# Layer norm, causal linear attention and a quantised Hadamard feed-forward layer

A Trainium2 kernel in raw Bass, and a series of changes to it. Each change is traced through the code, then its result is given.

Tokens are handled in groups of four 128-token tiles, and `over_groups` runs each engine's `step` once per group. The tensor engine forms the projections, transposes, scores and output products in PSUM. The scalar and vector engines drain those banks, build the feature maps, invert the denominators in `den`, quantise the Hadamard branch and divide, while GPSIMD does the layer-norm power, the low parts of the feature maps and of `y_sb`, and the residual. Sync loads inputs, stacks the query and key parts, and sends the inverted denominators through `den_rows` into `den_inv`. Each engine's instructions are issued in program order, and all ordering between engines rests on counted semaphores; inside `step` their thresholds grow with the group index `i` and, where tiles are counted, the tile index.

## The inputs

The reference program's inputs, by name, type and shape:

~~~text
L0_attn_x: float32 [8, 2048, 512]
L0_attn_Wq: float32 [512, 512]
L0_attn_Wk: float32 [512, 512]
L0_attn_Wv: float32 [512, 512]
L0_attn_Wp: float32 [512, 512]
L0_attn_bp: float32 [512]
L0_ffn_weight: float32 [512, 512]
~~~

## The kernel

This version passes the check below. Parts that the changes do not touch are left out, as marked.

~~~python
from contextlib import ExitStack
import concourse.bass as bass
from concourse import mybir
ALU = mybir.AluOpType
ACT = mybir.ActivationFunctionType
AXIS = mybir.AxisListType
ISA_MAX = bass.bass_isa.ReduceOp.max
F32 = mybir.dt.float32
F16 = mybir.dt.float16
U32 = mybir.dt.uint32
P = 128
E = 512
HEAD_DIM = 32
KC = E // P
HPB = P // HEAD_DIM
CHUNK = 128
STACK = 3 * HEAD_DIM
STACK_DMAS = 3 * HPB
TILES = 4
GROUP = TILES * CHUNK
LN_EPS = 1e-5
DEN_EPS = 1e-6
Q_MAX = 7.0
ABS_MIN = 1e-5
X_SCALE = 1024.0
W_SCALE = 256.0
V_SCALE = 2.0 ** -13
ROUND_LOW = 1536.0
ROUND = 1.5 * 2.0 ** 23 + 0x6600
HAD = float(1.0 / E ** 0.5)
def layer_kernel(nc, x, w_q, w_k, w_v, w_p, b_p, w_ffn, had128, out):
# ... lines 32 to 36 left out
    with ExitStack() as ctx:
        def sb(name, shape, dt):
            return ctx.enter_context(nc.sbuf_tensor(name, shape, dt))
        def sem(name):
            return ctx.enter_context(nc.semaphore(name))
# ... lines 42 to 97 left out
        DEN_REP = HEAD_DIM // HPB
        den = sb("den", [P, GROUP], F32)
        den_rows = nc.dram_tensor("den_rows", (KC * HPB, GROUP), F32, kind="Internal").ap()
# ... lines 101 to 121 left out
        def bank(name):
            return ctx.enter_context(nc.psum_tensor(name, [P, E], F32))
# ... lines 124 to 174 left out
        ylo_ready = sem("ylo_ready")
        qt_full = sem("qt_full")
        qt_ready = sem("qt_ready")
        ffn_full = sem("ffn_full")
        ffn_drained = sem("ffn_drained")
# ... lines 180 to 184 left out
        def wait(eng, semaphore, count):
            if not (isinstance(count, int) and count <= 0):
                eng.wait_ge(semaphore, count)
        def over_groups(eng, step):
            step(0, True, groups == 1)
            if groups > 2:
                with eng.Fori(1, groups - 1) as i:
                    step(i, False, False)
            if groups > 1:
                step(groups - 1, False, True)
        def cols(j):
            return slice(j * CHUNK, (j + 1) * CHUNK)
        block = ctx.enter_context(nc.Block())
        @block.sync
        def _(sp):
            for i, w in enumerate((w_q, w_k, w_v, w_p)):
                sp.dma_start(raw[i], w.rearrange("(c p) e -> p c e", p=P)).then_inc(w_loaded[i], 16)
            sp.dma_start(raw_ffn, w_ffn.rearrange("(c p) e -> p c e", p=P)).then_inc(w_loaded[4], 16)
            sp.dma_start(signs[:, 0, :], had128).then_inc(signs_loaded, 16)
            sp.dma_start(bp_row[:], b_p.rearrange("(a e) -> a e", a=1).broadcast_to([P, E])).then_inc(bp_loaded, 16)
            sp.dma_start(x_in[:], xg[0]).then_inc(x_loaded, 16)
            def store(i):
                sp.wait_ge(o_ready, TILES * (i + 1))
                sp.dma_start(og[bass.ds(i, 1)].rearrange("a p t e -> p (a t) e"), xb[:]).then_inc(o_stored, 16)
            def step(i, first, last):
                def stack_parts(stack, stacked, part, ready, slots):
                    sp.wait_ge(ready, KC * (i + 1))
                    for slot in slots:
                        for h in range(HPB):
                            sp.dma_start(stack[slot * HEAD_DIM:(slot + 1) * HEAD_DIM, :, h, :],
                                         part[h * HEAD_DIM:(h + 1) * HEAD_DIM, :, :]).then_inc(stacked, 16)
                wait(sp, a_full, TILES * KC * i)
                stack_parts(q_stack, q_stacked, q_hi, qhi_ready, (0, 1))
                stack_parts(q_stack, q_stacked, q_lo, qlo_ready, (2,))
                if not first:
                    store(i - 1)
                stack_parts(k_stack, k_stacked, k_hi, khi_ready, (0, 2))
                stack_parts(k_stack, k_stacked, k_lo, klo_ready, (1,))
                wait(sp, inv_loaded, 16 * HPB * i)
                sp.wait_ge(inv_ready, i + 1)
                sp.dma_start(den_rows, den[0:P:DEN_REP, :]).then_inc(inv_stored, 16)
                sp.wait_ge(inv_stored, 16 * (i + 1))
                for h in range(HPB):
                    sp.dma_start(den_inv[h * HEAD_DIM:(h + 1) * HEAD_DIM, :, :],
                                 den_rows[h:KC * HPB:HPB, :].unsqueeze(0).broadcast_to([HEAD_DIM, KC, GROUP])
                                 ).then_inc(inv_loaded, 16)
                if not last:
                    sp.wait_ge(xn_ready, TILES * (i + 1))
                    sp.wait_ge(xb_ready, TILES * (i + 1))
                    sp.dma_start(x_in[:], xg[bass.ds(i + 1, 1)].rearrange("a p t e -> p (a t) e")
                                 ).then_inc(x_loaded, 16)
            over_groups(sp, step)
            store(groups - 1)
            sp.wait_ge(o_stored, 16 * groups)
        @block.gpsimd
        def _(pool):
# ... lines 241 to 246 left out
            for h in range(HPB):
                rows = slice(h * HEAD_DIM, (h + 1) * HEAD_DIM)
                pool.wait_ge(const_pool, 5 + h)
                pool.memset(head_block[rows, rows], 1.0).then_inc(const_pool, 1)
# ... lines 251 to 255 left out
            pool.wait_ge(const_pool, 7 + HPB)
            pool.tensor_copy(ident16[:], ident[:]).then_inc(const_pool, 1)
            pool.wait_ge(w_abs_done, 4)
            pool.partition_all_reduce(w_pow[:], w_abs[:], P, ISA_MAX).then_inc(w_max_done, 1)
            def layer_norm_rstd(i):
                pool.wait_ge(ln_stats, 10 * (i + 1))
                wait(pool, xn_ready, TILES * i)
                pool.tensor_tensor(rstd[:], var_eps[:], minus_half[:], ALU.pow).then_inc(ln_rstd, 1)
                pool.wait_ge(ln_rstd, 2 * i + 1)
                pool.tensor_tensor(shift[:], mean_neg[:], rstd[:], ALU.mult).then_inc(ln_rstd, 1)
            def residual(i):
                pool.wait_ge(x_loaded, 16 * (i + 1))
                for t in range(TILES):
                    pool.tensor_tensor(xb[:, t, :], x_in[:, t, :], bp_row[:], ALU.add).then_inc(xb_ready, 1)
            def add_residual(i, t):
                pool.wait_ge(both_ready, TILES * i + t + 1)
                pool.tensor_tensor(xb[:, t, :], both[:, 0, :], xb[:, t, :], ALU.add).then_inc(o_ready, 1)
            layer_norm_rstd(0)
            pool.wait_ge(bp_loaded, 16)
            pool.wait_ge(wsr_done, 1)
            def step(i, first, last):
                for phi, hi, lo, hi_ready, lo_ready in ((phi_q, q_hi, q_lo, qhi_ready, qlo_ready),
                                                        (phi_k, k_hi, k_lo, khi_ready, klo_ready)):
# ... lines 279 to 288 left out
                def y_low(j):
                    pool.wait_ge(yhi_ready, TILES * i + j + 1)
                    wait(pool, wp_full, TILES * i + j - 1)
                    pool.tensor_tensor(y_lo[:, j % 2, :], y_sb[:, 0, :], y_hi[:, j % 2, :],
                                       ALU.subtract).then_inc(ylo_ready, 1)
# ... lines 294 to 313 left out
        def _(act):
# ... lines 315 to 329 left out
            act.wait_ge(wsr_full, 1)
            act.activation(ws_row[:], ps_y[1][:], ACT.Copy).then_inc(wsr_done, 1)
            def high_part(i, t):
                act.wait_ge(xt_full, TILES * i + t + 1)
                wait(act, u_full, TILES * i)
                act.activation(xt_hi[:, :, cols(t)], ps_t[t % 2][:].rearrange("p (c n) -> p c n", c=KC),
                               ACT.Copy, scale=X_SCALE).then_inc(xhi_ready, 1)
            def layer_norm_apply(i, t):
                if t == 0:
                    act.wait_ge(ln_rstd, 2 * (i + 1))
                    wait(act, q_stacked, STACK_DMAS * 16 * i)
                act.activation(xn[:, t, :], x_in[:, t, :], ACT.Identity, scale=rstd[:, t:t + 1],
                               bias=shift[:, t:t + 1]).then_inc(xn_ready, 1)
            for t in range(TILES):
                layer_norm_apply(0, t)
            for t in range(TILES):
                high_part(0, t)
            def step(i, first, last):
                def phi_high(w, m):
                    ready, hi, hi_ready = ((q_ready, q_hi, qhi_ready), (k_ready, k_hi, khi_ready))[w]
                    phi = (phi_q, phi_k)[w]
                    if w == 1 and m == 0:
                        wait(act, k_stacked, STACK_DMAS * 16 * i)
                    act.wait_ge(ready, KC * i + m + 1)
                    act.activation(hi[:, m, :], phi[:, m, :], ACT.Copy).then_inc(hi_ready, 1)
                for w, (full, parts, ready) in enumerate(((q_full, q_parts, q_ready), (k_full, k_parts, k_ready))):
                    for m in range(KC):
                        act.wait_ge(full, KC * i + m + 1)
                        if w == 1 and m < 2:
                            act.wait_ge(q_ready, KC * i + m + 3)
                        elif w == 1 or m >= 2:
                            act.wait_ge(ready, KC * i + m - 1)
                        else:
                            wait(act, k_ready, KC * i + m - 1)
                        act.activation(phi_e[:, m % 2, :], ps_p[m % 2][:], ACT.Relu,
                                       scale=g_neg[:, w:w + 1]).then_inc(parts, 1)
                        act.activation(phi_z[:, m % 2, :], ps_p[m % 2][:], ACT.Identity,
                                       scale=g_qk[:, w:w + 1], bias=phi_scale[:, w:w + 1]).then_inc(parts, 1)
                        act.wait_ge(parts, 3 * (KC * i + m) + 1)
                        act.activation(phi_e[:, m % 2, :], phi_e[:, m % 2, :], ACT.Exp,
                                       scale=-1.0).then_inc(parts, 1)
                        if w == 1 and m == 0:
                            phi_high(0, KC - 1)
                        elif m:
                            phi_high(w, m - 1)
                def keys_by_token(j):
                    act.wait_ge(kt_full, TILES * i + j + 1)
                    wait(act, kv_full, TILES * i + j - 1)
                    act.activation(k_tok[:, j % 2, :], ps_t[0][:], ACT.Copy).then_inc(ktok_ready, 1)
                wait(act, y_full, TILES * i)
                for t in range(TILES):
                    act.wait_ge(v_full, TILES * i + t + 1)
                    act.activation(v_tok[:, t, :], ps_p[0][:], ACT.Copy, scale=V_SCALE).then_inc(v_ready, 1)
                    if t == 0:
                        phi_high(1, KC - 1)
                    if t == TILES - 1:
                        keys_by_token(0)
                    act.wait_ge(u_full, TILES * i + t + 1)
                    wait(act, u_sums, 2 * (TILES * i + t))
                    act.activation(u_half[:], ps_p[1][:, E // 2:], ACT.Copy).then_inc(u_half_ready, 1)
                    if t == 1:
                        act.wait_ge(den_full, i + 1)
                        wait(act, inv_stored, 16 * i)
                        act.activation(den[:], ps_y[1][:], ACT.Identity, bias=eps_scaled[:, 0:1]).then_inc(den_ready, 1)
                def y_high(j):
                    act.wait_ge(y_ready, TILES * i + j + 1)
                    wait(act, wp_full, TILES * i + j - 1)
                    act.activation(y_hi[:, j % 2, :], y_sb[:, 0, :], ACT.Copy).then_inc(yhi_ready, 1)
                for j in range(TILES):
                    if j:
                        keys_by_token(j)
                    if j == TILES - 1 and not last:
                        for t in range(TILES - 1):
                            layer_norm_apply(i + 1, t)
                    act.wait_ge(qt_full, TILES * i + j + 1)
                    wait(act, ffn_full, TILES * i + j - 1)
                    act.activation(qt[:, j % 2, :], ps_t1_f16, ACT.Copy, bias=-ROUND_LOW).then_inc(qt_ready, 1)
                    if j == TILES - 1 and not last:
                        high_part(i + 1, 0)
                        layer_norm_apply(i + 1, TILES - 1)
                        high_part(i + 1, 1)
                    act.wait_ge(ffn_full, TILES * i + j + 1)
                    act.wait_ge(u_small, 5 * (TILES * i + j + 1))
                    wait(act, both_ready, TILES * i + j - 1)
                    act.activation(ffn[:, j % 2, :], ps_o[:], ACT.Copy,
                                   scale=tok_scale[:, j:j + 1]).then_inc(ffn_drained, 1)
                    if j:
                        y_high(j - 1)
                if not last:
                    for t in range(2, TILES):
                        high_part(i + 1, t)
                y_high(TILES - 1)
            over_groups(act, step)
        @block.vector
        def _(dve):
            dve.memset(s_sum[:], 0.0).then_inc(const_dve, 1)
            for i in range(4):
# ... lines 427 to 452 left out
            dve.wait_ge(w_scales, 2)
            dve.reciprocal(w_abs[:], w_pow[:]).then_inc(w_scales, 1)
            dve.wait_ge(w_scales, 3)
            dve.tensor_scalar(w_inv[:], w_abs[:], W_SCALE, None, ALU.mult).then_inc(w_scales, 1)
# ... lines 457 to 461 left out
            dve.tensor_tensor(g_out[:], g_out[:], w_pow[:, 3:4], ALU.mult).then_inc(w_scales, 1)
            dve.reciprocal(g_qk[:], phi_scale[:]).then_inc(w_scales, 1)
            dve.wait_ge(w_scales, 9)
            dve.tensor_scalar(phi_scale[:], g_qk[:], 16.0, None, ALU.mult).then_inc(w_scales, 1)
            dve.wait_ge(w_scales, 10)
            dve.scalar_tensor_tensor(out=g_qk[:], in0=w_pow[:, 0:2], scalar=1.0 / (W_SCALE * X_SCALE),
                                     in1=phi_scale[:], op0=ALU.mult, op1=ALU.mult).then_inc(w_scales, 1)
            dve.scalar_tensor_tensor(out=eps_scaled[:], in0=phi_scale[:, 0:1], scalar=DEN_EPS,
                                     in1=phi_scale[:, 1:2], op0=ALU.mult, op1=ALU.mult).then_inc(w_scales, 1)
            dve.wait_ge(w_scales, 12)
            n = 0
            for w, (hi, lo) in enumerate(((wq_hi, wq_lo), (wk_hi, wk_lo), (wv_hi, wv_lo), (wp_hi, wp_lo))):
                for k in range(KC):
# ... lines 475 to 477 left out
                    n += 1
            def layer_norm_stats(i, t):
                if t == 0:
                    dve.wait_ge(x_loaded, 16 * (i + 1))
                dve.bn_stats(stats[:, t, :], x_in[:, t, :]).then_inc(ln_stats, 1)
            def layer_norm_variance(i):
                for t in range(TILES):
                    dve.bn_aggr(mv[:, t, :], stats[:, t, :]).then_inc(ln_stats, 1)
                dve.wait_ge(ln_stats, 10 * i + 2 * TILES)
                wait(dve, ln_rstd, 2 * i)
                dve.tensor_scalar(var_eps[:], mv[:, :, 1], LN_EPS, None, ALU.add).then_inc(ln_stats, 1)
                dve.tensor_scalar(mean_neg[:], mv[:, :, 0], -1.0, None, ALU.mult).then_inc(ln_stats, 1)
            def add_projections(i, t):
                dve.wait_ge(wp_full, TILES * i + t + 1)
                dve.wait_ge(ffn_ready, TILES * i + t + 1)
                wait(dve, o_ready, TILES * i + t)
                dve.scalar_tensor_tensor(out=both[:, 0, :], in0=ps_o[:], scalar=g_out[:, 0:1],
                                         in1=ffn[:, t % 2, :], op0=ALU.mult, op1=ALU.add).then_inc(both_ready, 1)
            def low_part(i, t):
                dve.wait_ge(xhi_ready, TILES * i + t + 1)
                dve.scalar_tensor_tensor(out=xt_lo[:, :, cols(t)], in0=ps_t[t % 2][:].rearrange("p (c n) -> p c n", c=KC),
                                         scalar=X_SCALE, in1=xt_hi[:, :, cols(t)],
                                         op0=ALU.mult, op1=ALU.subtract).then_inc(xlo_ready, 1)
            for t in range(TILES):
                layer_norm_stats(0, t)
            dve.wait_ge(ln_stats, TILES)
            dve.memset(z_carry[:], 0.0).then_inc(const_dve, 1)
            layer_norm_variance(0)
            for t in range(TILES):
                low_part(0, t)
            def step(i, first, last):
                wait(dve, s_ready, 5 * i)
                dve.tensor_scalar(s_sum[:], s_sum[:], carry_on[:, bass.ds(i, 1)], None, ALU.mult).then_inc(s_ready, 1)
                source = z_carry if first else z_last
                dve.tensor_scalar(z_carry[:], source[:], carry_on[:, bass.ds(i, 1)], None, ALU.mult).then_inc(zc_ready, 1)
                wait(dve, y_full, TILES * i)
                for w, (phi, parts, ready) in enumerate(((phi_q, q_parts, q_ready), (phi_k, k_parts, k_ready))):
                    for m in range(KC):
                        dve.wait_ge(parts, 3 * (KC * i + m + 1))
                        dve.scalar_tensor_tensor(out=phi[:, m, :], in0=phi_e[:, m % 2, :], scalar=phi_scale[:, w:w + 1],
                                                 in1=phi_z[:, m % 2, :], op0=ALU.mult, op1=ALU.max).then_inc(ready, 1)
                        if w == 1:
                            if m == 0:
                                dve.wait_ge(zc_ready, 5 * i + 1)
                                wait(dve, y_ready, TILES * i)
                            dve.wait_ge(k_ready, KC * i + m + 1)
                            dve.tensor_tensor_scan(z_cum[:, m, :], phi_k[:, m, :], phi_k[:, m, :], z_carry[:, m:m + 1],
                                                   ALU.add, ALU.bypass).then_inc(z_ready, 1)
                            dve.wait_ge(z_ready, KC * i + m + 1)
                            dve.tensor_copy(z_last[:, m:m + 1], z_cum[:, m, GROUP - 1:]).then_inc(zc_ready, 1)
                            dve.wait_ge(zc_ready, 5 * i + m + 2)
                            dve.tensor_tensor(qz[:, m, :], z_cum[:, m, :], phi_q[:, m, :], ALU.mult).then_inc(qz_ready, 1)
                        if w == 0 and m == 3 and not first:
                            add_projections(i - 1, TILES - 1)
                def butterfly(t):
                    dve.wait_ge(u_half_ready, TILES * i + t + 1)
                    dve.tensor_tensor(u_round[:, t, 0:E // 2], ps_p[1][:, 0:E // 2], u_half[:], ALU.add).then_inc(u_sums, 1)
                    dve.tensor_tensor(u_round[:, t, E // 2:], ps_p[1][:, 0:E // 2], u_half[:],
                                      ALU.subtract).then_inc(u_sums, 1)
                def quantise(t):
                    at = TILES * i + t
                    dve.wait_ge(u_sums, 2 * (at + 1))
                    dve.tensor_reduce(u_abs[:, t:t + 1], u_round[:, t, :], AXIS.X, ALU.max,
                                      apply_absolute_value=True).then_inc(u_small, 1)
                    dve.wait_ge(u_small, 5 * at + 1)
                    dve.tensor_scalar(u_max[:, t:t + 1], u_abs[:, t:t + 1], HAD / X_SCALE, ABS_MIN,
                                      ALU.mult, ALU.max).then_inc(u_small, 1)
                    dve.wait_ge(u_small, 5 * at + 2)
                    dve.reciprocal(u_inv[:, t:t + 1], u_max[:, t:t + 1]).then_inc(u_small, 1)
                    dve.wait_ge(u_small, 5 * at + 3)
                    dve.tensor_scalar(u_mul[:, t:t + 1], u_inv[:, t:t + 1], Q_MAX * HAD / X_SCALE, None,
                                      ALU.mult).then_inc(u_small, 1)
                    dve.tensor_scalar(tok_scale[:, t:t + 1], u_max[:, t:t + 1], 1.0 / Q_MAX, None,
                                      ALU.mult).then_inc(u_small, 1)
                    dve.wait_ge(u_small, 5 * at + 5)
                    dve.tensor_scalar(u_round[:, t, :], u_round[:, t, :], u_mul[:, t:t + 1], ROUND,
                                      ALU.mult, ALU.add).then_inc(u_ready, 1)
                wait(dve, qt_full, TILES * i)
                for t in range(TILES):
                    butterfly(t)
                    if t < 2:
                        quantise(t)
                    if t == 1:
                        dve.wait_ge(den_ready, i + 1)
                        dve.reciprocal(den[:], den[:]).then_inc(inv_ready, 1)
                def mask_scores(j, m):
                    dve.wait_ge(a_full, KC * (TILES * i + j) + m + 1)
                    if m == 0:
                        wait(dve, y_full, TILES * i + j)
                    dve.tensor_tensor(a_sb[:, m, :].rearrange("p (h n) -> p h n", h=HPB),
                                      ps_p[m % 2][:].rearrange("p (h n) -> p h n", h=HPB),
                                      causal[:, :].unsqueeze(1).broadcast_to([P, HPB, CHUNK]),
                                      ALU.mult).then_inc(a_ready, 1)
                def divide(j):
                    dve.wait_ge(y_full, TILES * i + j + 1)
                    if j == 0:
                        dve.wait_ge(inv_loaded, 16 * HPB * (i + 1))
                    wait(dve, ylo_ready, TILES * i + j)
                    dve.tensor_tensor(y_sb[:, 0, :].rearrange("p (c n) -> p c n", c=KC),
                                      ps_y[j % 2][:].rearrange("p (c n) -> p c n", c=KC),
                                      den_inv[:, :, cols(j)], ALU.mult).then_inc(y_ready, 1)
                mask_scores(0, 0)
                mask_scores(0, 1)
                for j in range(TILES):
                    mask_scores(j, 2)
                    mask_scores(j, 3)
                    if j:
                        divide(j - 1)
                    if j == TILES - 1 and not last:
                        low_part(i + 1, 0)
                        low_part(i + 1, 1)
                    dve.wait_ge(kv_full, TILES * i + j + 1)
                    dve.wait_ge(sdiag_ready, TILES * i + j + 1)
                    dve.wait_ge(s_ready, 5 * i + j + 1)
                    if j == 2 and not last:
                        dve.wait_ge(ln_stats, 10 * (i + 1) + TILES)
                    dve.tensor_tensor(s_sum[:], ps_kv[:], s_sum[:], ALU.add).then_inc(s_ready, 1)
                    if j == 2 and not last:
                        layer_norm_variance(i + 1)
                    if j < 2:
                        quantise(j + 2)
                    if j < TILES - 1:
                        mask_scores(j + 1, 0)
                        mask_scores(j + 1, 1)
                    if j == 1 and not last:
                        layer_norm_stats(i + 1, 0)
                        layer_norm_stats(i + 1, 1)
                    if j in (1, 2):
                        add_projections(i, j - 1)
                    if j == 1 and not last:
                        layer_norm_stats(i + 1, 2)
                        layer_norm_stats(i + 1, 3)
                    if j == TILES - 1:
                        if not last:
                            low_part(i + 1, 2)
                            low_part(i + 1, 3)
                        divide(j)
                        add_projections(i, j - 1)
            over_groups(dve, step)
            add_projections(groups - 1, TILES - 1)
        @block.tensor
        def _(pe):
# ... lines 620 to 622 left out
            for w in range(4):
                for k in range(KC):
                    wait(pe, wt_lo, n - 1)
                    for c in range(KC):
                        last_t = pe.transpose(ps_p[n % 2][:, cols(c)], raw[w][:, c, k * P:(k + 1) * P], ident[:])
                    last_t.then_inc(wt_full, 1)
                    n += 1
            pe.wait_ge(tern_done, 4 + 2 * KC)
            for k in range(KC):
                wait(pe, ternt_done, k - 1)
                for c in range(KC):
                    last_t = pe.transpose(ps_t[k % 2][:, cols(c)], tern[:, c, k * P:(k + 1) * P], ident[:])
                last_t.then_inc(ternt_full, 1)
            pe.wait_ge(wsd_done, KC)
            pe.matmul(ps_y[1][:], ones[:], phi_e[:, 0, :], start=True, stop=True).then_inc(wsr_full, 1)
            def transpose_x(i, t):
                pe.wait_ge(xn_ready, TILES * i + t + 1)
                if t >= 2:
                    pe.wait_ge(xlo_ready, TILES * i + t - 1)
                elif isinstance(i, int) and i == 0:
                    pe.wait_ge(ternt_done, KC)
                else:
                    pe.wait_ge(ktok_ready if t == 0 else qt_ready, TILES * i)
                for k in range(KC):
                    last_t = pe.transpose(ps_t[t % 2][:, cols(k)], xn[:, t, k * P:(k + 1) * P], ident[:])
                last_t.then_inc(xt_full, 1)
            for t in range(TILES):
                transpose_x(0, t)
# ... lines 651 to 653 left out
            def split_product(psum, parts):
                n_mm = len(parts)
                for n_at, (lhs, rhs) in enumerate(parts):
                    mm = pe.matmul(psum, lhs, rhs, start=(n_at == 0), stop=(n_at == n_mm - 1))
                return mm
            def project_out(i, t):
                pe.wait_ge(yhi_ready, TILES * i + t + 1)
                pe.wait_ge(ylo_ready, TILES * i + t + 1)
                if t < TILES - 1:
                    pe.wait_ge(ffn_drained, TILES * i + t + 2)
                else:
                    pe.wait_ge(both_ready, TILES * i + t)
                split_product(ps_o[:], [
                    (y[:, t % 2, m * P:(m + 1) * P], wt[:, m, :]) for m in range(KC)
                    for y, wt in ((y_hi, wp_hi), (y_hi, wp_lo), (y_lo, wp_hi))]).then_inc(wp_full, 1)
            def step(i, first, last):
                pe.wait_ge(xlo_ready, TILES * (i + 1))
                for (hi, lo), full, w in (((wq_hi, wq_lo), q_full, 0), ((wk_hi, wk_lo), k_full, 1)):
                    for m in range(KC):
# ... lines 673 to 676 left out
                        else:
                            pe.wait_ge(q_parts if w == 0 else k_parts, 3 * (KC * i + m - 2) + 2)
                        mc = slice(m * P, (m + 1) * P)
                        split_product(ps_p[m % 2][:], [
                            (wt[:, k, mc], xt[:, k, :]) for k in range(KC)
                            for wt, xt in ((hi, xt_hi), (hi, xt_lo), (lo, xt_hi))]).then_inc(full, 1)
                        if w == 0 and m == 2 and not first:
                            project_out(i - 1, TILES - 1)
                def denominators():
                    pe.wait_ge(qz_ready, KC * (i + 1))
                    wait(pe, y_ready, TILES * i)
                    for m in range(KC):
                        mm = pe.matmul(ps_y[1][m * HEAD_DIM:(m + 1) * HEAD_DIM, :], head_block[:, 0:P:HPB],
                                       qz[:, m, :], start=True, stop=True, skip_group_check=True)
                    mm.then_inc(den_full, 1)
                def transpose_k(j):
                    if j == 0:
                        pe.wait_ge(k_ready, KC * (i + 1))
                        pe.wait_ge(xlo_ready, TILES * (i + 1))
                    else:
                        pe.wait_ge(ktok_ready, TILES * i + j)
                    for m in range(KC):
                        last_t = pe.transpose(ps_t[0][:, m * P:(m + 1) * P], phi_k[:, m, cols(j)], ident[:])
                    last_t.then_inc(kt_full, 1)
                for t in range(TILES):
                    if t == 0:
                        pe.wait_ge(k_parts, 3 * (KC * i + 2) + 2)
                    else:
                        pe.wait_ge(v_ready, TILES * i + t)
                    split_product(ps_p[0][:], [
                        (xt[:, k, cols(t)], wt[:, k, :]) for k in range(KC)
                        for xt, wt in ((xt_hi, wv_hi), (xt_hi, wv_lo), (xt_lo, wv_hi))]).then_inc(v_full, 1)
                    if t == 0:
                        pe.wait_ge(k_parts, 3 * (KC * i + 3) + 2)
                    else:
                        pe.wait_ge(u_sums, 2 * (TILES * i + t))
                    if t == TILES - 1:
                        transpose_k(0)
                    for half in range(2):
                        mm = split_product(ps_p[1][:, half * (E // 2):(half + 1) * (E // 2)], [
                            (xt[:, 2 * half + k, cols(t)], had[:, k, :]) for k in range(2)
                            for xt in (xt_hi, xt_lo)])
                    mm.then_inc(u_full, 1)
                    if t == 1:
                        denominators()
                def scores(j, m):
                    if j == 0 and m == 0:
                        pe.wait_ge(v_ready, TILES * (i + 1))
                    elif j == 0 and m == 1:
                        pe.wait_ge(u_sums, 2 * TILES * (i + 1))
                    else:
                        pe.wait_ge(a_ready, KC * (TILES * i + j) + m - 1)
                    for h in range(HPB):
                        mm = pe.matmul(ps_p[m % 2][:, h * CHUNK:(h + 1) * CHUNK], k_stack[0:STACK, m, h, cols(j)],
                                       q_stack[0:STACK, m, h, cols(j)], start=True, stop=True)
                    mm.then_inc(a_full, 1)
                pe.wait_ge(q_stacked, STACK_DMAS * 16 * (i + 1))
                pe.wait_ge(k_stacked, STACK_DMAS * 16 * (i + 1))
                scores(0, 0)
                for j in range(TILES):
                    pe.wait_ge(u_ready, TILES * i + j + 1)
                    if j:
                        pe.wait_ge(qt_ready, TILES * i + j)
                    for k in range(KC):
                        last_t = pe.transpose(ps_t1_f16[:, cols(k)], u_low16[:, j, k * P:(k + 1) * P], ident16[:])
                    last_t.then_inc(qt_full, 1)
                    pe.wait_ge(ktok_ready, TILES * i + j + 1)
                    pe.wait_ge(s_ready, 5 * i + j + 1)
                    for m in range(KC):
                        mc = slice(m * P, (m + 1) * P)
                        mm = pe.matmul(ps_kv[:, mc], k_tok[:, j % 2, mc], v_tok[:, j, mc], start=True, stop=True)
                    mm.then_inc(kv_full, 1)
                    if j == 0:
                        scores(0, 1)
                    scores(j, 2)
                    if j == TILES - 1 and not last:
                        transpose_x(i + 1, 0)
                    scores(j, 3)
                    if j == TILES - 1 and not last:
                        transpose_x(i + 1, 1)
                    pe.wait_ge(qt_ready, TILES * i + j + 1)
                    if j == 0:
                        wait(pe, both_ready, TILES * i)
                    elif j == 1:
                        pe.wait_ge(ffn_drained, TILES * i + 1)
                    else:
                        pe.wait_ge(both_ready, TILES * i + j - 1)
                    for k in range(KC):
                        mm = pe.matmul(ps_o[:], qt[:, j % 2, cols(k)], tern_t[:, k, :],
                                       start=(k == 0), stop=(k == KC - 1))
                    mm.then_inc(ffn_full, 1)
                    if j < TILES - 1:
                        transpose_k(j + 1)
                    pe.wait_ge(sdiag_ready, TILES * i + j + 1)
                    if j == 1:
                        pe.wait_ge(den_ready, i + 1)
                    wait(pe, y_ready, TILES * i + j - 1)
                    for m in range(KC):
                        mc = slice(m * P, (m + 1) * P)
                        pe.matmul(ps_y[j % 2][:, mc], s_diag[:, j % 2, mc], phi_q[:, m, cols(j)],
                                  start=(m == 0), stop=False, skip_group_check=True)
                    for m in range(KC):
                        pe.wait_ge(a_ready, KC * (TILES * i + j) + m + 1)
                        for h in range(HPB):
                            rows = slice(h * HEAD_DIM, (h + 1) * HEAD_DIM)
                            mm = pe.matmul(ps_y[j % 2][rows, m * P:(m + 1) * P],
                                           v_tok[:, j, m * P + h * HEAD_DIM:m * P + (h + 1) * HEAD_DIM],
                                           a_sb[:, m, h * CHUNK:(h + 1) * CHUNK],
                                           start=False, stop=(m == KC - 1), skip_group_check=True)
                    mm.then_inc(y_full, 1)
                    if j < TILES - 1:
                        scores(j + 1, 0)
                        scores(j + 1, 1)
                    elif not last:
                        transpose_x(i + 1, 2)
                        transpose_x(i + 1, 3)
                    if j:
                        project_out(i, j - 1)
            over_groups(pe, step)
            project_out(groups - 1, TILES - 1)
_INS = ["L0_attn_x", "L0_attn_Wq", "L0_attn_Wk", "L0_attn_Wv", "L0_attn_Wp", "L0_attn_bp", "L0_ffn_weight"]
def kernel(**inputs):
    import numpy as _np
# ... lines 800 to 804 left out
    for name in _INS:
        a = _np.ascontiguousarray(inputs[name])
        arrays[f"in_{name}_dram"] = a
        args.append(nc.dram_tensor(f"in_{name}_dram", a.shape, _mybir.dt.from_np(a.dtype), kind="ExternalInput").ap())
    had128 = _np.array([[-1.0 if bin(a & b).count("1") % 2 else 1.0 for b in range(128)] for a in range(128)],
                       dtype=_np.float32)
    arrays["in_had128_dram"] = had128
    args.append(nc.dram_tensor("in_had128_dram", had128.shape, _mybir.dt.float32, kind="ExternalInput").ap())
    shape = inputs["L0_attn_x"].shape
    args.append(nc.dram_tensor("out_0_dram", shape, _mybir.dt.float32, kind="ExternalOutput").ap())
# ... lines 815 to 818 left out
~~~

## The check

Each version is built for the chip and then run in the instruction-level simulator with its race detector on. The run must end, and the outputs must be finite and agree with the reference within bounds. A version can fail by a data race (a PSUM bank conflict among them), a semaphore race, a deadlock, NaN or inf, wrong values, a read of memory that it has not written, or a refusal by the build. The simulator fills memory that was never written with NaN and refuses most reads of bytes that still belong to an earlier tile.

## Change 1, to the kernel above

~~~diff
--- before.py
+++ after.py
@@ -221,7 +221,7 @@
                 stack_parts(k_stack, k_stacked, k_hi, khi_ready, (0, 2))
                 stack_parts(k_stack, k_stacked, k_lo, klo_ready, (1,))
                 wait(sp, inv_loaded, 16 * HPB * i)
-                sp.wait_ge(inv_ready, i + 1)
+                sp.wait_ge(inv_ready, 2 * (i + 1))
                 sp.dma_start(den_rows, den[0:P:DEN_REP, :]).then_inc(inv_stored, 16)
                 sp.wait_ge(inv_stored, 16 * (i + 1))
                 for h in range(HPB):
@@ -413,8 +413,6 @@
                     wait(act, both_ready, TILES * i + j - 1)
                     act.activation(ffn[:, j % 2, :], ps_o[:], ACT.Copy,
                                    scale=tok_scale[:, j:j + 1]).then_inc(ffn_drained, 1)
-                    if j:
-                        y_high(j - 1)
                 if not last:
                     for t in range(2, TILES):
                         high_part(i + 1, t)
@@ -552,6 +550,11 @@
                     dve.wait_ge(u_small, 5 * at + 5)
                     dve.tensor_scalar(u_round[:, t, :], u_round[:, t, :], u_mul[:, t:t + 1], ROUND,
                                       ALU.mult, ALU.add).then_inc(u_ready, 1)
+                def reciprocals(half):
+                    if half == 0:
+                        dve.wait_ge(den_ready, i + 1)
+                    at = slice(half * (GROUP // 2), (half + 1) * (GROUP // 2))
+                    dve.reciprocal(den[:, at], den[:, at]).then_inc(inv_ready, 1)
                 wait(dve, qt_full, TILES * i)
                 for t in range(TILES):
                     butterfly(t)
~~~

The change makes sync wait for `inv_ready` at `2 * (i + 1)`, removes the `y_high(j - 1)` call from the scalar engine's `j` loop, and defines `reciprocals(half)` on the vector engine. Two things are to be checked: whether `inv_ready` gains two increments in every group, and whether `yhi_ready` reaches, for every tile, the counts that `y_low` and `project_out` wait for.

`inv_ready` rises at `dve.reciprocal(den[:], den[:]).then_inc(inv_ready, 1)`, which stands under `if t == 1:` and runs once per group. The diff defines `reciprocals(half)` but adds no call, so group 0 brings the count to 1. Sync waits there for `2 * (i + 1)`, which is 2, ahead of the copies that raise `inv_loaded`. The vector engine's next reciprocal of `den` belongs to group 1, behind `divide(0)` of group 0, and `divide(0)` waits for `inv_loaded` at 64. Sync and the vector engine wait for each other.

The `y_high` call that remains is `y_high(TILES - 1)`, after the scalar engine's `j` loop. At the end of `j == 1` in group 0 the tensor engine enters `project_out(i, 0)` and waits for `yhi_ready` at 1. The scalar engine, in `j == 2`, waits for `qt_full` at 3, which the tensor engine adds in its own `j == 2`, behind that `project_out`. This second circle closes without the first. Sync reaches its wait earlier, because that wait directly follows the `k_stack` copies needed before `scores(0, 0)`.

Verdict: it deadlocks.

Result: the version deadlocked.

~~~text
DeadlockException: Deadlock detected!
simulate(): machine quiescent with 8 timeline(s) still parked — deadlock:
  Core 0: PE waits for ACT, ACT waits for PE.
  The program has branches, so an instruction said to be still to come may never run.
  Core 0: PE is stuck at I-2388 (EventSemaphore, just before kernel.py:660): yhi_ready (Sem166) is 0 and must be >= 1. ACT I-688 (Activation, kernel.py:397) would add 1, but comes 24 instructions after I-652, where ACT is stuck; 2 more instructions would add to it.
  Core 0: ACT is stuck at I-652 (EventSemaphore, just before kernel.py:406): qt_full (Sem168) is 2 and must be >= 3. PE I-2406 (Matmult, kernel.py:744) would add 1, but comes 17 instructions after I-2388, where PE is stuck; 9 more instructions would add to it.
[cut]
~~~

## Change 2, to the kernel above

~~~diff
--- before.py
+++ after.py
@@ -387,10 +387,6 @@
                     act.wait_ge(u_full, TILES * i + t + 1)
                     wait(act, u_sums, 2 * (TILES * i + t))
                     act.activation(u_half[:], ps_p[1][:, E // 2:], ACT.Copy).then_inc(u_half_ready, 1)
-                    if t == 1:
-                        act.wait_ge(den_full, i + 1)
-                        wait(act, inv_stored, 16 * i)
-                        act.activation(den[:], ps_y[1][:], ACT.Identity, bias=eps_scaled[:, 0:1]).then_inc(den_ready, 1)
                 def y_high(j):
                     act.wait_ge(y_ready, TILES * i + j + 1)
                     wait(act, wp_full, TILES * i + j - 1)
@@ -398,6 +394,10 @@
                 for j in range(TILES):
                     if j:
                         keys_by_token(j)
+                    else:
+                        act.wait_ge(den_full, i + 1)
+                        wait(act, inv_stored, 16 * i)
+                        act.activation(den[:], ps_y[1][:], ACT.Identity, bias=eps_scaled[:, 0:1]).then_inc(den_ready, 1)
                     if j == TILES - 1 and not last:
                         for t in range(TILES - 1):
                             layer_norm_apply(i + 1, t)
~~~

The change moves the scalar engine's copy of `ps_y[1]` into `den` from `t == 1` of the value loop to `j == 0` of the following loop. Two things are to be checked: whether `ps_y[1]` keeps the denominators until the moved copy has read them, and whether all scalar-engine waits ahead of that copy can be met while `butterfly(2)` comes after the vector engine's `den_ready` wait.

The denominators are written to `ps_y[1]` by `denominators()` in the tensor engine's `t == 1`. Its next write to that bank is the `j == 1` product into `ps_y[j % 2]`, behind `pe.wait_ge(den_ready, i + 1)`, which the moved copy still increments. The bank keeps its contents until the copy has read them.

The vector engine's value loop runs `butterfly(0)`, `quantise(0)`, `butterfly(1)`, `quantise(1)`, then stops at `dve.wait_ge(den_ready, i + 1)`. In group 0 `u_sums` is 4 by then, and `butterfly(2)` lies behind that wait. The scalar engine must finish all four values of `t` before the moved copy. Its `u_half` copy for `t == 2` needs `u_sums` at 4 and passes.

At `t == 3` the scalar engine calls `keys_by_token(0)` and waits for `kt_full` at 1. `transpose_k(0)` on the tensor engine comes after `pe.wait_ge(u_sums, 2 * (TILES * i + t))`, which is 6. The fifth and sixth increments are `butterfly(2)`'s. So the vector engine waits for the scalar engine's `den_ready`, the scalar engine for the tensor engine's `kt_full`, and the tensor engine for the vector engine's `u_sums`: a deadlock.

Verdict: it deadlocks.

Result: the version deadlocked.

~~~text
DeadlockException: Deadlock detected!
simulate(): machine quiescent with 19 timeline(s) still parked — deadlock:
  core 0 I-1246: parked on SemWait { wait: SyncWait { sync_type: semaphore, id: 159, ant_name: Some("den_ready"), wait_mode: sem_ge_imm, wait_value: Some(1), wait_reg: None }, receive_overhead_ns: 7 }
  core 0 I-1248: parked on DeviceAcquire { device: Engine { engine: DVE, component: WAIT_STAGE }, role: OTHER, parts: DeviceParts { mask: 65535, mode: 0 } }
  core 0 I-1249: parked on DeviceAcquire { device: Engine { engine: DVE, component: WAIT_STAGE }, role: OTHER, parts: DeviceParts { mask: 65535, mode: 0 } }
  core 0 I-1251: parked on DeviceAcquire { device: Engine { engine: DVE, component: WAIT_STAGE }, role: OTHER, parts: DeviceParts { mask: 65535, mode: 0 } }
[cut]
~~~

## Change 3, to the kernel above

~~~diff
--- before.py
+++ after.py
@@ -511,6 +511,7 @@
                 source = z_carry if first else z_last
                 dve.tensor_scalar(z_carry[:], source[:], carry_on[:, bass.ds(i, 1)], None, ALU.mult).then_inc(zc_ready, 1)
                 wait(dve, y_full, TILES * i)
+                wait(dve, qz_ready, KC * i)
                 for w, (phi, parts, ready) in enumerate(((phi_q, q_parts, q_ready), (phi_k, k_parts, k_ready))):
                     for m in range(KC):
                         dve.wait_ge(parts, 3 * (KC * i + m + 1))
@@ -518,7 +519,7 @@
                                                  in1=phi_z[:, m % 2, :], op0=ALU.mult, op1=ALU.max).then_inc(ready, 1)
                         if w == 1:
                             if m == 0:
-                                dve.wait_ge(zc_ready, 5 * i + 1)
+                                dve.wait_ge(zc_ready, 2 * i + 1)
                                 wait(dve, y_ready, TILES * i)
                             dve.wait_ge(k_ready, KC * i + m + 1)
                             dve.tensor_tensor_scan(z_cum[:, m, :], phi_k[:, m, :], phi_k[:, m, :], z_carry[:, m:m + 1],
~~~

The change adds a vector-engine wait on `qz_ready` at `KC * i` before the `phi` loop and changes the `zc_ready` threshold before the first scan from `5 * i + 1` to `2 * i + 1`. Two things are to be checked: whether the scaled `z_carry` is complete before `tensor_tensor_scan` reads it in every group, and whether earlier groups' increments alone satisfy the `qz_ready` wait.

Each group adds 5 to `zc_ready`: one from the `tensor_scalar` that scales `z_carry`, four from the `z_last` copies. In group 0 the old and new thresholds are both 1, so the wait names the scaling. From group 1 on, `2 * i + 1` is no more than `5 * i`, and earlier groups alone meet it.

What holds the scan there is the following `dve.wait_ge(k_ready, KC * i + m + 1)`. At m = 0 earlier groups have left `k_ready` at 4i, so 4i + 1 means this group's first `phi_k` write has completed. That write sits behind the scaling on the same engine, with four `phi_q` writes between. The Trainium skill's VectorE page says a semaphore, or one intervening op, removes the stale read of a just-written [P, 1] operand; here the `phi_q` writes and the first `phi_k` write intervene, and the semaphore waited on is that `phi_k` write's. `z_carry` is complete before every scan.

`qz_ready` rises once per `m` at the `qz` product, four times a group. The new wait asks for 4i; in group 0 `wait` drops it. All 4i increments come from vector instructions ahead of the wait in the same queue, so earlier groups alone satisfy it.

Verdict: it passes the check.

Result: the version passed the check.
